# A change to a kernel

A Trainium2 kernel in raw Bass. Each change is traced through the code before it is run; then its result is given, and at the end why.

## The inputs

From the reference program:

~~~python
kernel_name = 'mk_adaln_attn_ffn_d1_seqx_r8_47e517'
~~~

The reference program's inputs, by name, type and shape:

~~~text
x: float32 [4, 256, 256]
fside_BxSxS_0: float32 [4, 256, 256]
cond_512: float32 [4, 64]
L0_cond_w: float32 [256]
L0_cond_u: float32 [256]
L0_attn_W_K: float32 [16, 128, 256]
L0_attn_W_Q: float32 [16, 128, 256]
L0_attn_W_V: float32 [16, 128, 256]
L0_attn_W_O: float32 [256, 2048]
L0_cond2_w: float32 [256]
L0_cond2_u: float32 [256]
L0_ffn_gate_w: float32 [8, 256]
L0_ffn_expert_w: float32 [8, 256, 256]
L0_ffn_expert_b: float32 [8, 256]
~~~

## The kernel

This version passes the check below. Parts that the changes do not touch are left out, as marked.

~~~python
import concourse.bass as bass
import concourse.mybir as mybir
from concourse.alu_op_type import AluOpType as ALU
ACT = mybir.ActivationFunctionType
AX = mybir.AxisListType
F32, F32R, U32 = mybir.dt.float32, mybir.dt.float32r, mybir.dt.uint32
P = 128
B, T, C = 4, 256, 256
TD = 64
H, DH = 16, 128
E = 8
CB = C // P
N = B * T
GROUPS, GH = 4, 4
TT = T // P
SLOT_Q, SLOT_K, SLOT_V, SLOT_O = range(4)
EXPERT_SLOTS = (SLOT_V, SLOT_Q, SLOT_K, SLOT_O)
# ... lines 18 to 21 left out
EXP_LIMIT = 10686474581524.463
BLOCKS = [(g, b) for b in range(B) for g in (0, 1)] + [(g, b) for g in (2, 3) for b in range(B)]
UNITS = GH * len(BLOCKS)
LAST_BLOCK = [max(i for i, (g, _) in enumerate(BLOCKS) if g == group) for group in range(GROUPS)]
CONDS = [(b, w) for w in (0, 1) for b in range(B)]
COND_START = (None, None, 5, 13, 21, 29, 37, 45)
COND_DVE, COND_ACT, COND_POOL = (13, 13), (9, 7), (5, 5)
# ... lines 29 to 39 stand in the diff
SHARES_ACT = (2, 3)
GATE_STEPS = 14
WARM = 5
def cond_base(n, per_kind):
    return sum(per_kind[CONDS[m][1]] for m in range(2 - n % 2, n, 2))
def build(nc, ctx, ap):
    def sb(name, shape, dt):
        return ctx.enter_context(nc.sbuf_tensor(name, shape, dt))
    def sem(name):
        return ctx.enter_context(nc.semaphore(name))
    xT = sb("xT", [P, B, CB, T], F32)
    fT = sb("fT", [P, B, CB, T], F32)
    wu = sb("wu", [P, 4, CB], F32)
    temb = sb("temb", [TD, B], F32)
    ones = sb("ones", [TD, P], F32)
    gate_w = sb("gate_w", [P, CB, E], F32)
    expert_b = sb("expert_b", [E, C], F32)
    identf = sb("identf", [P, P], F32)
    negmask = sb("negmask", [P, 2, P], F32)
    iota = sb("iota", [P, E], F32)
    tf = sb("tf", [P, B], F32)
    tdec = sb("tdec", [P, B], F32)
    tout = sb("tout", [P, B], F32)
    thalf = sb("thalf", [P, B], F32)
    ew = sb("ew", [P, 2, CB], F32)
    decay = sb("decay", [P, 2, CB, B], F32)
    rest = sb("rest", [P, 2, CB, B], F32)
    tiles = sb("tiles", [P, 2, 7, CB, T], F32)
    num2 = sb("num2", [P, B, CB, T], F32)
    y2 = sb("y2", [P, B, CB, T], F32)
    y_hi = sb("y_hi", [P, B, CB, T], F32R)
    y_lo = sb("y_lo", [P, B, CB, T], F32R)
    raw = sb("raw", [P, 4, CB, GH * DH], F32)
    w_hi = sb("w_hi", [P, 2, 4, CB, GH * DH], F32R)
    w_lo = sb("w_lo", [P, 2, 4, CB, GH * DH], F32R)
    qk = sb("qk", [P, 2, 2, 2 * T], F32R)
# ... lines 76 to 86 left out
    logit = sb("logit", [P, TT, E], F32)
    best = sb("best", [P, TT, E], F32)
    besti = sb("besti", [P, TT, E], U32)
    bestf = sb("bestf", [P, TT, E], F32)
# ... lines 91 to 95 left out
    gsec = sb("gsec", [P, TT, E], F32)
    gates = sb("gates", [P, B, TT, E], F32)
    acc = fT
    def ps(name):
        return ctx.enter_context(nc.psum_tensor(name, [P, 512], F32))
    psQK = [ps("psQK0"), ps("psQK1")]
    psV = ps("psV")
    psS = [ps("psS0"), ps("psS1")]
# ... lines 104 to 113 stand in the diff
    raw_v, raw_qk, raw_o = sem("raw_v"), sem("raw_qk"), sem("raw_o")
    consts, const_step, ones_set, tsummed = sem("consts"), sem("const_step"), sem("ones_set"), sem("tsummed")
    pre_dve, pre_act = sem("pre_dve"), sem("pre_act")
    f_dve, f_act = sem("f_dve"), sem("f_act")
    c_dve, c_act, c_pool = ([sem(f"c_{n}{k}") for k in range(2)] for n in ("dve", "act", "pool"))
    yhi_done, ylo_done = sem("yhi_done"), sem("ylo_done")
    whi_v, whi_qk, whi_o = sem("whi_v"), sem("whi_qk"), sem("whi_o")
    wlo_v, wlo_qk, wlo_o = sem("wlo_v"), sem("wlo_qk"), sem("wlo_o")
    qk_done, qk_hi_done, qk_ready = sem("qk_done"), sem("qk_hi_done"), sem("qk_ready")
    v_done, v_hi_done, v_ready = sem("v_done"), sem("v_hi_done"), sem("v_ready")
    scored, masked, maxed, exped, recipd, shared = (sem(n) for n in ("scored", "masked", "maxed", "exped", "recipd", "shared"))
    turned, pT_hi_done, pT_ready = sem("turned"), sem("pT_hi_done"), sem("pT_ready")
    pv_done, z_hi_done, z_ready = sem("pv_done"), sem("z_hi_done"), sem("z_ready")
    o_done, x_added = sem("o_done"), sem("x_added")
    tanh_done, y2_done, y2hi_done, y2lo_done = (sem(n) for n in ("tanh_done", "y2_done", "y2hi_done", "y2lo_done"))
# ... lines 129 to 134 stand in the diff
    def cols(t, b):
        return t[:, b]
    def halves(bank):
        return bank[:].rearrange("p (c n) -> p c n", c=2)
    f_ek, f_ekv, f_euk, f_eukv = (halves(bank) for bank in (psQK[0], psQK[1], psS[0], psT))
    f_xd, f_xn = [psV[:, 0:T], psS[1][:, 0:T]], [psZ[:, 0:T], psO[:, 0:T]]
    t0 = tiles[:, 0]
    f_e1 = t0[:, XD]
    def w_view(t, kind, part):
        if kind == "qk":
            return t[:, SLOT_Q:SLOT_K + 1, :, part * DH:(part + 1) * DH]
        return t[:, SLOT_V if kind == "v" else SLOT_O, part]
    PARTS = {"qk": GH, "v": 2, "o": 2}
# ... lines 148 to 152 left out
    def _(sp):
        def load_qk(g):
            if g:
                sp.wait_ge(wlo_qk, g * GH)
            sp.dma_start(raw[:, SLOT_Q:SLOT_K + 1], ap["weights"][g, :, SLOT_Q:SLOT_K + 1]).then_inc(raw_qk, 16)
        def load_v(g):
            if g:
                sp.wait_ge(wlo_v, g * 2)
            sp.dma_start(raw[:, SLOT_V], ap["weights"][g, :, SLOT_V]).then_inc(raw_v, 16)
        def load_o(g):
            if g:
                sp.wait_ge(wlo_o, g * 2)
            sp.dma_start(raw[:, SLOT_O], ap["weights"][g, :, SLOT_O]).then_inc(raw_o, 16)
        def load_f(lo, hi, landed):
            sp.dma_start(fT[:, lo:hi], ap["fT"][:, lo:hi]).then_inc(landed, 16)
        def load_x(lo, hi, landed):
            sp.dma_start(xT[:, lo:hi], ap["xT"][:, lo:hi]).then_inc(landed, 16)
        load_f(0, 1, in_f0)
        sp.wait_ge(in_f0, 16)
        load_qk(0)
        load_x(0, 1, in_x0)
        load_v(0)
# ... lines 175 to 185 stand in the diff
        for b in range(B):
            for t in range(TT):
                sp.wait_ge(expert_read, 8 * b + 6 + t + 1)
                sp.dma_start(ap["out"][(b * TT + t) * P:(b * TT + t + 1) * P, :], acc[:, b, t]).then_inc(stored, 16)
        sp.wait_ge(stored, 16 * B * TT)
    @block.gpsimd
    def _(pool):
        pool.memset(ones[:], 1.0).then_inc(ones_set, 1)
        pool.memset(identf[:], 0.0).then_inc(const_step, 1)
        pool.memset(negmask[:], 0.0).then_inc(const_step, 1)
        pool.wait_ge(const_step, 2)
        pool.affine_select(out=identf[:], in_=identf[:], compare_op=ALU.not_equal, fill=1.0, base=0,
                           pattern=[[-1, P]], channel_multiplier=1).then_inc(consts, 1)
        pool.affine_select(out=negmask[:, 1], in_=negmask[:, 1], compare_op=ALU.is_ge, fill=MASKED, base=0,
# ... lines 200 to 203 left out
        def refill(kind, g, part):
            hi, lo = {"v": (whi_v, wlo_v), "qk": (whi_qk, wlo_qk), "o": (whi_o, wlo_o)}[kind]
            pool.wait_ge(hi, g * PARTS[kind] + part + 1)
            pool.tensor_tensor(w_view(w_lo[:, g % 2], kind, part), w_view(raw, kind, part),
                               w_view(w_hi[:, g % 2], kind, part).bitcast(F32), ALU.subtract).then_inc(lo, 1)
        def products(n):
# ... lines 210 to 212 left out
            def ekv():
                pool.wait_ge(c_act[k], a0 + 1)
                pool.tensor_tensor(t[:, EKV], t[:, EK], f, ALU.mult).then_inc(c_pool[k], 1)
            def clamp():
                pool.wait_ge(c_act[k], a0 + 3)
                pool.tensor_scalar(t[:, EUK], t[:, EUK], EXP_LIMIT, None, ALU.min).then_inc(c_pool[k], 1)
            def den():
                pool.wait_ge(c_dve[k], d0 + 7)
                pool.wait_ge(c_pool[k], p0 + 2)
                pool.tensor_tensor(t[:, XD], t[:, EUK], t[:, GD], ALU.add).then_inc(c_pool[k], 1)
            def eukv():
                pool.wait_ge(c_dve[k], d0 + 5)
                pool.tensor_tensor(t[:, EKV], t[:, EUK], f, ALU.mult).then_inc(c_pool[k], 1)
            def num():
                pool.wait_ge(c_dve[k], d0 + 9)
                pool.wait_ge(c_pool[k], p0 + 4)
                pool.tensor_tensor(t[:, XN], t[:, GN], t[:, EKV], ALU.add).then_inc(c_pool[k], 1)
            return {"ekv": ekv, "clamp": clamp, "den": den, "eukv": eukv, "num": num, "y_low": lambda: y_low(n)}
        def shares(u):
# ... lines 232 to 234 left out
            pool.tensor_scalar(prob[:, k, P:3 * P], prob[:, k, P:3 * P], rsum[:, k, 1:2], None, ALU.mult).then_inc(shared, 1)
        def y_low(n):
            b, k = CONDS[n][0], n % 2
            pool.wait_ge(yhi_done, b)
            pool.tensor_tensor(cols(y_lo, b), tiles[:, k, XN], cols(y_hi, b).bitcast(F32), ALU.subtract).then_inc(ylo_done, 1)
        def y2_low(b):
            pool.wait_ge(y2hi_done, b + 1)
            pool.tensor_tensor(cols(y_lo, b), cols(y2, b), cols(y_hi, b).bitcast(F32), ALU.subtract).then_inc(y2lo_done, 1)
        work = {}
        def at(u, f, *args):
            work.setdefault(u, []).append((f, args))
# ... lines 246 to 268 left out
    def _(act):
        def refill(kind, g, part):
            landed, hi = {"v": (raw_v, whi_v), "qk": (raw_qk, whi_qk), "o": (raw_o, whi_o)}[kind]
            act.wait_ge(landed, g * 16 + 16)
            if g > 1:
                freed, per_block = {"v": (v_done, TT), "qk": (qk_done, GH), "o": (o_done, CB)}[kind]
                act.wait_ge(freed, per_block * (LAST_BLOCK[g - 2] + 1))
            act.activation(w_view(w_hi[:, g % 2], kind, part), w_view(raw, kind, part), ACT.Copy).then_inc(hi, 1)
        def scaled(x, w, c, b):
            return act.activation(x[:, 0:T - 1], x[:, 0:T - 1], ACT.Copy, scale=rest[:, w, c, b:b + 1])
        act.dma_start(temb[:], ap["temb"]).then_inc(in_temb, 16)
        act.dma_start(wu[:], ap["wu"]).then_inc(in_wu, 16)
        act.wait_ge(in_wu, 16)
        act.activation(ew[:], wu[:, 0:4:2], ACT.Exp).then_inc(pre_act, 1)
        act.wait_ge(pre_act, 1)
        act.activation(ew[:], ew[:], ACT.Exp, scale=-1.0).then_inc(pre_act, 1)
        act.wait_ge(tsummed, 1)
        act.activation(tf[:], ts, ACT.Exp, scale=-1.0).then_inc(pre_act, 1)
        act.wait_ge(f_dve, 1)
# ... lines 288 to 306 stand in the diff
            b, w = CONDS[n]
            k, d0, a0, p0 = n % 2, cond_base(n, COND_DVE), cond_base(n, COND_ACT), cond_base(n, COND_POOL)
            t = tiles[:, k]
            def exps():
                act.wait_ge(c_dve[k], d0 + 1)
                act.activation(t[:, EK], t[:, EK], ACT.Exp).then_inc(c_act[k], 1)
                for c in range(CB):
                    act.activation(t[:, EUK, c], fT[:, b, c], ACT.Exp,
                                   bias=wu[:, 2 * w + 1, c:c + 1]).then_inc(c_act[k], 1)
            def sxd():
                for c in range(CB):
                    act.wait_ge(c_dve[k], d0 + 2 + c)
                    scaled(t[:, XD, c], w, c, b).then_inc(c_act[k], 1)
            def sxn():
                for c in range(CB):
                    act.wait_ge(c_dve[k], d0 + 4 + c)
                    scaled(t[:, XN, c], w, c, b).then_inc(c_act[k], 1)
            def e1():
                act.wait_ge(landed_x(b), 16)
                act.wait_ge(c_dve[k], d0 + 3)
                act.wait_ge(c_pool[k], p0 + 1)
                act.activation(t[:, EK], cols(xT, b), ACT.Exp, scale=-1.0).then_inc(c_act[k], 1)
                act.wait_ge(c_act[k], a0 + 8)
                act.activation(t[:, EK], t[:, EK], ACT.Copy, bias=1.0).then_inc(c_act[k], 1)
            def yhi():
                act.wait_ge(c_dve[k], d0 + 13)
                act.activation(cols(y_hi, b), t[:, XN], ACT.Copy).then_inc(yhi_done, 1)
            return {"exps": exps, "sxd": sxd, "sxn": sxn, "e1": e1, "yhi": yhi}
        def tanh(b):
# ... lines 336 to 338 left out
            else:
                act.wait_ge(y2_done, b - 1)
            act.activation(tiles[:, b % 2, EK], cols(xT, b), ACT.Tanh, scale=0.5).then_inc(tanh_done, 1)
        def y2_high(b):
            act.wait_ge(y2_done, b + 1)
            act.activation(cols(y_hi, b), cols(y2, b), ACT.Copy).then_inc(y2hi_done, 1)
        def base_copy(b):
# ... lines 346 to 359 stand in the diff
                act.wait_ge(scored, u - 1)
            act.activation(qk_hi[:, u % 2], psQK[u % 2][:], ACT.Copy).then_inc(qk_hi_done, 1)
        def v_high(i, t):
            act.wait_ge(v_done, TT * i + t + 1)
            if i > 1:
                act.wait_ge(pv_done, GH * (i - 1))
            act.activation(v_hi[:, i % 2, t], psV[:], ACT.Copy).then_inc(v_hi_done, 1)
        def exps(u):
            k = u % 2
            for n, (q, lo, hi) in enumerate(((1, P, 3 * P), (0, 0, P))):
                act.wait_ge(maxed, 2 * u + n + 1)
                ins = act.activation(prob[:, k, lo:hi], prob[:, k, lo:hi], ACT.Exp, scale=-1.0,
                                     bias=ntop[:, k, q:q + 1], accum_out=ssum[:, k, q:q + 1])
            ins.then_inc(exped, 1)
        def shares(u):
            k = u % 2
            act.wait_ge(recipd, u + 1)
            act.activation(prob[:, k, 0:P], prob[:, k, 0:P], ACT.Copy, scale=rsum[:, k, 0:1])
            act.activation(prob[:, k, P:3 * P], prob[:, k, P:3 * P], ACT.Copy, scale=rsum[:, k, 1:2]).then_inc(shared, 1)
        def pT_high(u):
            act.wait_ge(turned, u + 1)
            if u > 1:
                act.wait_ge(pv_done, u - 1)
            act.activation(pT[:, u % 2, 0, P:4 * P], psT[:, 0:3 * P], ACT.Copy).then_inc(pT_hi_done, 1)
        def z_high(u):
            i, h = u // GH, u % GH
            act.wait_ge(pv_done, u + 1)
            if i > 1:
                act.wait_ge(o_done, CB * (i - 1))
            act.activation(z_hi[:, i % 2, h], psZ[:, 0:T], ACT.Copy).then_inc(z_hi_done, 1)
        work = {}
        def at(u, place, f, *args):
            work.setdefault((u, place), []).append((f, args))
        for n in range(1, len(CONDS)):
            pieces = cond(n)
            for name, (u, place) in (ACT_FIRST if n == 1 else ACT_PLACES).items():
                if name not in ("e1", "yhi") or CONDS[n][1] == 0:
                    at(u if n == 1 else COND_START[n] + u, place, pieces[name])
        for g, places in REFILL.items():
            for kind, part, u in places:
# ... lines 400 to 424 stand in the diff
            if h < TT and u:
                v_high(i, h)
            do(u, "M")
            if u + 2 < UNITS:
                qk_high(u + 2)
            if 2 <= u:
                z_high(u - 2)
            if u in SHARES_ACT:
                shares(u)
            if 1 <= u:
                pT_high(u - 1)
            do(u, "E")
        z_high(UNITS - 2)
# ... lines 438 to 443 stand in the diff
        gate_exp(2)
        y2_high(3)
        gate_exp(3)
        for b in (2, 3):
            gates_copy(b)
            base_copy(b)
    @block.vector
    def _(dve):
        dve.wait_ge(in_f0, 16)
        dve.tensor_scalar(t0[:, EK], cols(fT, 0), LIMIT, None, ALU.min).then_inc(f_dve, 1)
        dve.wait_ge(pre_act, 3)
        dve.tensor_scalar(tf[:], tf[:], 1.0, None, ALU.add).then_inc(pre_dve, 1)
        dve.wait_ge(pre_dve, 1)
        dve.reciprocal(tf[:], tf[:]).then_inc(pre_dve, 1)
        dve.wait_ge(pre_dve, 2)
        dve.tensor_scalar(tdec[:], tf[:], 0.5, 0.5, ALU.mult, ALU.add).then_inc(pre_dve, 1)
        dve.wait_ge(pre_dve, 3)
        for c in range(CB):
            dve.tensor_scalar(decay[:, 0, c], tdec[:], ew[:, 0, c:c + 1], None, ALU.mult).then_inc(pre_dve, 1)
        def dec(w, c, b):
            return decay[:, w, c, b:b + 1].to_broadcast([P, T])
        def forward(out, x, w, c, b):
            return dve.tensor_tensor_scan(out, dec(w, c, b), x, 0.0, ALU.mult, ALU.add)
        def backward(out, x, w, c, b):
            return dve.tensor_tensor_scan(out[:, ::-1], dec(w, c, b), x[:, ::-1], 0.0, ALU.mult, ALU.add)
        dve.wait_ge(pre_dve, 5)
        dve.wait_ge(f_act, 1)
# ... lines 471 to 482 stand in the diff
        for c in range(CB):
            dve.wait_ge(f_act, 4 + c)
            backward(t0[:, GD, c], f_xd[c], 0, c, 0).then_inc(f_dve, 1)
        dve.wait_ge(f_act, 3)
        dve.scalar_tensor_tensor(f_eukv, f_euk, EXP_LIMIT, cols(fT, 0), ALU.min, ALU.mult).then_inc(f_dve, 1)
# ... lines 488 to 499 stand in the diff
            dve.scalar_tensor_tensor(f_xd[c], f_xd[c], 1e-8, f_e1[:, c], ALU.max, ALU.mult).then_inc(f_dve, 1)
        def first_y(c):
            dve.tensor_tensor(f_xn[c], f_eukv[:, c], t0[:, GN, c], ALU.add).then_inc(f_dve, 1)
            dve.wait_ge(f_dve, 17 + 4 * c)
            dve.scalar_tensor_tensor(f_xn[c], f_xn[c], tout[:, 0:1], t0[:, GD, c], ALU.mult, ALU.mult).then_inc(f_dve, 1)
        def first_y_low(c):
            dve.wait_ge(f_act, 10 + c)
            dve.tensor_tensor(y_lo[:, 0, c], f_xn[c], y_hi[:, 0, c].bitcast(F32), ALU.subtract).then_inc(f_dve, 1)
        def cond(n):
            b, w = CONDS[n]
            k, d0, a0, p0 = n % 2, cond_base(n, COND_DVE), cond_base(n, COND_ACT), cond_base(n, COND_POOL)
            t, f = tiles[:, k], cols(fT, b)
            def clamp():
# ... lines 513 to 539 left out
            def den():
                dve.wait_ge(c_pool[k], p0 + 3)
                if w == 0:
                    dve.wait_ge(c_act[k], a0 + 9)
                    dve.scalar_tensor_tensor(t[:, XD], t[:, XD], 1e-8, t[:, EK], ALU.max, ALU.mult).then_inc(c_dve[k], 1)
# ... lines 545 to 549 left out
            def y():
                dve.wait_ge(c_pool[k], p0 + 5)
                dve.wait_ge(c_dve[k], d0 + 12)
                if w == 0:
                    dve.scalar_tensor_tensor(t[:, XN], t[:, XN], tout[:, b:b + 1], t[:, GD], ALU.mult, ALU.mult).then_inc(c_dve[k], 1)
                else:
                    dve.scalar_tensor_tensor(cols(num2, b), t[:, XN], thalf[:, b:b + 1], t[:, GD], ALU.mult, ALU.mult).then_inc(c_dve[k], 1)
            return {"min": clamp, "xd": xd, "xn": xn, "gd": gd, "gn": gn, "den": den,
                    "r0": lambda: recip(0), "r1": lambda: recip(1), "y": y}
        def y2_last(b):
# ... lines 560 to 562 left out
            dve.scalar_tensor_tensor(cols(y2, b), tiles[:, b % 2, EK], 1.0, cols(num2, b), ALU.add, ALU.mult).then_inc(y2_done, 1)
        def maxima(u):
# ... lines 565 to 568 left out
            dve.tensor_tensor(first_mask[:, k], psS[k][:, P:2 * P], negmask[:, 1], ALU.add).then_inc(masked, 1)
            dve.tensor_tensor_reduce(prob[:, k, P:3 * P], psS[k][:, 2 * P:4 * P], negmask[:].rearrange("p a n -> p (a n)"),
                                     -SCALE, HUGE, ALU.add, ALU.min, ntop[:, k, 1:2]).then_inc(maxed, 1)
            dve.wait_ge(masked, u + 1)
            dve.tensor_tensor_reduce(prob[:, k, 0:P], psS[k][:, 0:P], first_mask[:, k], -SCALE, HUGE,
                                     ALU.add, ALU.min, ntop[:, k, 0:1]).then_inc(maxed, 1)
# ... lines 575 to 577 left out
        def qk_low(u):
            dve.wait_ge(qk_hi_done, u + 1)
            dve.tensor_tensor(qk_lo[:, u % 2], psQK[u % 2][:], qk_hi[:, u % 2].bitcast(F32), ALU.subtract).then_inc(qk_ready, 1)
        def v_low(i, t):
            dve.wait_ge(v_hi_done, TT * i + t + 1)
            dve.tensor_tensor(v_lo[:, i % 2, t], psV[:], v_hi[:, i % 2, t].bitcast(F32), ALU.subtract).then_inc(v_ready, 1)
        def pT_low(u):
            k = u % 2
            dve.wait_ge(pT_hi_done, u + 1)
            dve.tensor_tensor(pT[:, k, 1, P:4 * P], psT[:, 0:3 * P], pT[:, k, 0, P:4 * P].bitcast(F32),
                              ALU.subtract).then_inc(pT_ready, 1)
        def z_low(u):
            i, h = u // GH, u % GH
            dve.wait_ge(z_hi_done, u + 1)
            dve.tensor_tensor(z_lo[:, i % 2, h], psZ[:, 0:T], z_hi[:, i % 2, h].bitcast(F32),
                              ALU.subtract).then_inc(z_ready, 1)
        def add_output(i):
            b = BLOCKS[i][1]
            dve.wait_ge(o_done, CB * (i + 1))
            dve.tensor_tensor(cols(xT, b), halves(psO), cols(xT, b), ALU.add).then_inc(x_added, 1)
        def gate_first(b):
            n = b * GATE_STEPS
# ... lines 600 to 606 stand in the diff
            dve.wait_ge(gate_step, n + 3)
            dve.tensor_tensor(gap[:], best[:, :, 1], best[:, :, 0], ALU.subtract).then_inc(gate_step, 1)
            for t in range(TT):
                dve.max_index(besti[:, t], best[:, t], logit[:, t]).then_inc(gate_step, 1)
            dve.wait_ge(gate_step, n + 6)
            dve.tensor_copy(bestf[:], besti[:]).then_inc(gate_step, 1)
        def gate_last(b):
            n = b * GATE_STEPS
            dve.wait_ge(gate_soft, b + 1)
            dve.tensor_scalar(gden[:], gexp[:], 1.0, None, ALU.add).then_inc(gate_step, 1)
            dve.wait_ge(gate_step, n + 8)
            dve.reciprocal(gw1[:], gden[:]).then_inc(gate_step, 1)
            dve.wait_ge(gate_step, n + 9)
            dve.tensor_tensor(gw2[:], gexp[:], gw1[:], ALU.mult).then_inc(gate_step, 1)
            dve.wait_ge(gate_step, n + 10)
            for t in range(TT):
                dve.tensor_scalar(gates[:, b, t], iota[:], bestf[:, t, 0:1], gw1[:, t:t + 1], ALU.is_equal, ALU.mult).then_inc(gate_step, 1)
                dve.tensor_scalar(gsec[:, t], iota[:], bestf[:, t, 1:2], gw2[:, t:t + 1], ALU.is_equal, ALU.mult).then_inc(gate_step, 1)
            dve.wait_ge(gate_step, n + GATE_STEPS)
            dve.tensor_tensor(gates[:, b], gates[:, b], gsec[:], ALU.add).then_inc(gates_done, 1)
        def add_experts(j):
            b, slot, t = j // 8, j // TT % 4, j % TT
            a = acc[:, b, t]
            dve.wait_ge(gates_done, b + 1)
            dve.wait_ge(expert_done, j + 1)
            if slot:
                dve.wait_ge(expert_read, j - TT + 1)
            else:
                dve.wait_ge(base_added, b + 1)
            for e in range(2):
# ... lines 637 to 642 stand in the diff
            work.setdefault((u, place), []).append((f, args))
        for n in range(1, len(CONDS)):
            pieces = cond(n)
            for name, (u, place) in (DVE_FIRST if n == 1 else DVE_PLACES).items():
                at(u if n == 1 else COND_START[n] + u, place, pieces[name])
# ... lines 648 to 662 stand in the diff
        dve.wait_ge(f_dve, 15)
# ... lines 664 to 671 stand in the diff
        for u in range(UNITS):
            maxima(u)
            do(u, "M")
            reciprocals(u)
            i, h = u // GH, u % GH
            if h < TT:
                v_low(i, h)
            if u + 2 < UNITS:
# ... lines 680 to 684 left out
            do(u, "E")
# ... lines 686 to 708 left out
    def _(pe):
        def three(out, pairs, first=True, last=True):
            n = len(pairs)
            for k, ((ah, al), (bh, bl)) in enumerate(pairs):
                pe.matmul(out, ah, bh, start=first and k == 0, stop=False)
                pe.matmul(out, ah, bl, start=False, stop=False)
                ins = pe.matmul(out, al, bh, start=False, stop=last and k == n - 1)
            return ins
        def both(hi, lo, *index):
            return hi[index], lo[index]
        ALL = slice(None)
# ... lines 720 to 724 left out
        def project_qk_half(u, c):
            (g, b), h = BLOCKS[u // GH], u % GH
            for j, slot in enumerate((SLOT_Q, SLOT_K)):
                ins = three(psQK[u % 2][:, j * T:(j + 1) * T],
                            [(both(w_hi, w_lo, ALL, g % 2, slot, c, slice(h * DH, (h + 1) * DH)),
                              both(y_hi, y_lo, ALL, b, c))], c == j == 0, c == j == CB - 1)
            return ins
        def project_qk(u):
            (g, b), h = BLOCKS[u // GH], u % GH
            pe.wait_ge(wlo_qk, g * GH + h + 1)
            y_waits(b)
            pe.wait_ge(qk_ready, u - 1)
# ... lines 737 to 752 stand in the diff
            if u > 1:
                pe.wait_ge(maxed, 2 * (u - 1))
            for q, part in enumerate((qk_hi, qk_lo)):
                pe.matmul(psS[k][:, 0:T], part[:, k, 0:P], qk[:, k, :, T:T + P], start=q == 0, stop=q == 1)
            three(psS[k][:, T:2 * T], [(both(qk_hi, qk_lo, ALL, k, slice(P, T)),
                                        both(qk_hi, qk_lo, ALL, k, slice(T, 2 * T)))]).then_inc(scored, 1)
        def turn(u):
            pe.wait_ge(shared, u + 1)
            if u:
                pe.wait_ge(pT_ready, u)
            for n, c in enumerate((2, 0, 1)):
                ins = pe.transpose(psT[:, n * P:(n + 1) * P], prob[:, u % 2, c * P:(c + 1) * P], identf[:])
            ins.then_inc(turned, 1)
        def values(u):
            i, h, k = u // GH, u % GH, u % 2
            pe.wait_ge(pT_ready, u + 1)
            pe.wait_ge(v_ready, TT * (i + 1))
            if u:
                pe.wait_ge(z_ready, u)
            three(psZ[:, 0:T],
                  [(both(v_hi, v_lo, ALL, i % 2, kb, slice(h * DH, (h + 1) * DH)),
                    (pT[:, k, 0, (1 - kb) * T:(2 - kb) * T], pT[:, k, 1, (1 - kb) * T:(2 - kb) * T]))
                   for kb in range(TT)]).then_inc(pv_done, 1)
        def output(i, c):
            g = BLOCKS[i][0]
            pe.wait_ge(wlo_o, 2 * (g + 1))
            pe.wait_ge(z_ready, GH * (i + 1))
            if i:
                pe.wait_ge(x_added, i)
            o_hi, o_lo = (t[:, g % 2, SLOT_O].rearrange("p c n -> p (c n)").rearrange("p (h n) -> p h n", h=GH) for t in (w_hi, w_lo))
# ... lines 783 to 851 stand in the diff
        pe.wait_ge(consts, 3 + E)
        pe.wait_ge(f_dve, 7)
        for n in range(WARM):
            for c in range(CB):
                pe.matmul(psQK[0][:, c * T:(c + 1) * T], identf[:], fT[:, 0, c], start=True, stop=True)
        pe.wait_ge(wlo_qk, 2)
# ... lines 858 to 907 stand in the diff
    def channels_first(a):
        return np.ascontiguousarray(a.reshape(B, T, CB, P).transpose(3, 0, 2, 1))
    def by_channel(a):
        return a.reshape(a.shape[0], CB, P).transpose(2, 1, 0)
    weights = np.empty((GROUPS + 1, P, 4, CB, GH * DH), np.float32)
    for slot, name in ((SLOT_Q, "L0_attn_W_Q"), (SLOT_K, "L0_attn_W_K"), (SLOT_V, "L0_attn_W_V")):
        w = inputs[name]
        for g in range(GROUPS):
            weights[g, :, slot] = by_channel(w[g * GH:(g + 1) * GH].reshape(GH * DH, C))
    wo = inputs["L0_attn_W_O"].reshape(C, GROUPS, GH, DH).transpose(1, 3, 2, 0)
    weights[:GROUPS, :, SLOT_O] = wo.reshape(GROUPS, P, CB, GH * DH)
    we = inputs["L0_ffn_expert_w"].reshape(4, 2, CB, P, C).transpose(0, 3, 2, 1, 4)
    for k, slot in enumerate(EXPERT_SLOTS):
        weights[GROUPS, :, slot] = we[k].reshape(P, CB, GH * DH)
    wu = np.stack([inputs[n].reshape(CB, P).T for n in ("L0_cond_w", "L0_cond_u", "L0_cond2_w", "L0_cond2_u")], 1)
# ... lines 923 to 944 left out
~~~

## The check

Each version is built for the chip and then run in the instruction-level simulator with its race detector on. The run must end, and the outputs must be finite and agree with the reference within bounds. A version can fail by a data race, a semaphore race, a deadlock, NaN or inf, wrong values, a read of memory that it has not written, or a refusal by the build. The simulator fills memory that was never written with NaN and refuses most reads of bytes that still belong to an earlier tile. The race detector takes semaphore waits and drains, with what follows from them, as order. Queue order serves between TensorE's matmuls and transposes, except in the row-tile case below; on another engine it does not order a compute instruction's write after an earlier compute instruction's read, whatever the distance. It also counts as data races, when nothing orders them, two engines on one PSUM bank and 32-partition quadrant, reads included; two matmuls from different row tiles of one tiling mode into one bank and quadrant; and two Pool instructions in which different Q7 cores both read or both write the same 16 partitions, the cores being counted from each operand's start partition. A wait on an engine's compute instruction covers its earlier compute instructions. Most reads of SBUF or PSUM bytes last written under another tensor's name are refused, padding included.

## Change 1, to the kernel above

~~~diff
--- before.py
+++ after.py
@@ -29,11 +29,11 @@
 DVE_PLACES = {"min": (-3, "E"), "xd": (0, "M"), "xn": (1, "M"), "gd": (2, "M"), "gn": (3, "M"), "den": (4, "M"),
               "r0": (5, "M"), "r1": (6, "M"), "y": (7, "M")}
 ACT_PLACES = {"exps": (-2, "E"), "sxd": (0, "E"), "sxn": (1, "E"), "e1": (2, "E"), "yhi": (7, "E")}
-POOL_PLACES = {"ekv": 0, "clamp": 2, "den": 3, "eukv": 4, "num": 5, "y_low": 8}
+POOL_PLACES = {"ekv": -1, "clamp": 2, "den": 3, "eukv": 4, "num": 5, "y_low": 8}
 DVE_FIRST = {"xd": (0, "M"), "xn": (0, "E"), "gd": (1, "M"), "gn": (1, "E"), "den": (2, "M"), "r0": (2, "E"), "r1": (3, "M"), "y": (4, "M")}
 ACT_FIRST = {"sxd": (0, "E"), "sxn": (1, "M"), "e1": (1, "E"), "yhi": (4, "E")}
 POOL_FIRST = {"ekv": 0, "clamp": 1, "den": 2, "eukv": 3, "num": 4, "y_low": 5}
-REFILL = {1: (("qk", 0, 0), ("qk", 1, 1), ("v", 0, 1), ("qk", 2, 2), ("v", 1, 2), ("qk", 3, 3), ("o", 0, 5), ("o", 1, 8)),
+REFILL = {1: (("qk", 0, -1), ("qk", 1, 0), ("v", 0, 1), ("qk", 2, 2), ("v", 1, 2), ("qk", 3, 3), ("o", 0, 5), ("o", 1, 8)),
           2: (("qk", 0, 25), ("qk", 1, 26), ("v", 0, 26), ("qk", 2, 27), ("v", 1, 27), ("qk", 3, 29), ("o", 0, 32), ("o", 1, 33)),
           3: (("qk", 0, 34), ("qk", 1, 35), ("qk", 2, 37), ("qk", 3, 40), ("v", 0, 41), ("v", 1, 42), ("o", 0, 43), ("o", 1, 45)),
           4: (("v", 0, 48), ("v", 1, 49), ("qk", 0, 50), ("qk", 1, 51), ("qk", 2, 52), ("qk", 3, 53), ("o", 0, 54), ("o", 1, 55))}
@@ -104,10 +104,10 @@
     psT = ps("psT")
     psZ = ps("psZ")
     psO = ps("psO")
-    psE = [psQK[1], psS[0], psS[1], psQK[0]]
-    psB = [psQK[0], psT, psZ, psO]
-    psG = psV
-    psL = [psV, psQK[0], psV, psV]
+    psE = [psQK[0], psQK[1], psS[0], psS[1]]
+    psB = psV
+    psG = psZ[0:E, T:2 * T]
+    psL = psT[:, 3 * P:3 * P + B * TT * E]
     ts = psO[:, 0:B]
     in_temb, in_wu, in_late = sem("in_temb"), sem("in_wu"), sem("in_late")
     in_f0, in_f1, in_f23, in_x0, in_x1, in_x23 = (sem(f"in_{n}") for n in ("f0", "f1", "f23", "x0", "x1", "x23"))
@@ -129,6 +129,7 @@
     logits_done, gate_step, gate_soft, gates_done = (sem(n) for n in ("logits_done", "gate_step", "gate_soft", "gates_done"))
     gT_done, gT_copied, based, base_added = (sem(n) for n in ("gT_done", "gT_copied", "based", "base_added"))
     expert_done, expert_half, expert_read, stored = (sem(n) for n in ("expert_done", "expert_half", "expert_read", "stored"))
+    last_half = sem("last_half")
     block = ctx.enter_context(nc.Block())
     EK, EUK, EKV, XD, XN, GD, GN = range(7)
     gatesT = tiles[0:E, 0, XD:XN + 1].rearrange("e i c n -> e (i c) n")
@@ -175,11 +176,14 @@
         load_f(1, 2, in_f1)
         load_o(0)
         load_x(1, 2, in_x1)
+        load_qk(1)
+        load_v(1)
         load_f(2, 4, in_f23)
+        load_o(1)
         load_x(2, 4, in_x23)
         sp.dma_start(gate_w[:], ap["gate_w"]).then_inc(in_late, 16)
         sp.dma_start(expert_b[:], ap["expert_b"]).then_inc(in_late, 16)
-        for g in range(1, GROUPS + 1):
+        for g in range(2, GROUPS + 1):
             load_v(g)
             load_qk(g)
             load_o(g)
@@ -288,19 +292,24 @@
         act.activation(f_ek, t0[:, EK], ACT.Exp).then_inc(f_act, 1)
         for c in range(CB):
             act.activation(f_euk[:, c], fT[:, 0, c], ACT.Exp, bias=wu[:, 1, c:c + 1]).then_inc(f_act, 1)
-        act.wait_ge(pre_dve, 9)
+        act.wait_ge(pre_dve, 2)
+        act.activation(tout[:], tf[:], ACT.Copy, scale=0.2, bias=0.8).then_inc(pre_act, 1)
+        act.activation(thalf[:], tf[:], ACT.Copy, scale=0.1, bias=0.4).then_inc(pre_act, 1)
+        act.wait_ge(pre_dve, 7)
         for c in range(CB):
             act.wait_ge(f_dve, 2 + c)
             scaled(f_xd[c], 0, c, 0).then_inc(f_act, 1)
         for c in range(CB):
             act.wait_ge(f_dve, 5 + c)
             scaled(f_xn[c], 0, c, 0).then_inc(f_act, 1)
+        refill("qk", 0, 0)
+        refill("qk", 0, 1)
         act.wait_ge(in_x0, 16)
         act.activation(f_e1, cols(xT, 0), ACT.Exp, scale=-1.0).then_inc(f_act, 1)
         act.wait_ge(f_act, 8)
         act.activation(f_e1, f_e1, ACT.Copy, bias=1.0).then_inc(f_act, 1)
-        for h in range(GH):
-            refill("qk", 0, h)
+        refill("qk", 0, 2)
+        refill("qk", 0, 3)
         for part in range(2):
             refill("v", 0, part)
         def cond(n):
@@ -346,14 +355,14 @@
             act.wait_ge(based, b + 1)
             if b == 0:
                 act.wait_ge(c_dve[1], cond_base(7, COND_DVE) + COND_DVE[1])
-            act.activation(acc[:, b], psB[b][:].rearrange("p (t n) -> p t n", t=TT),
+            act.activation(acc[:, b], psB[:].rearrange("p (t n) -> p t n", t=TT),
                            ACT.Copy).then_inc(base_added, 1)
         def gate_exp(b):
             act.wait_ge(gate_step, b * GATE_STEPS + 4)
             act.activation(gexp[:], gap[:], ACT.Exp).then_inc(gate_soft, 1)
         def gates_copy(b):
             act.wait_ge(gT_done, b + 1)
-            act.activation(gatesT[:, b], psG[0:E, T // 2:T // 2 + T], ACT.Copy).then_inc(gT_copied, 1)
+            act.activation(gatesT[:, b], psG, ACT.Copy).then_inc(gT_copied, 1)
         def qk_high(u):
             act.wait_ge(qk_done, u + 1)
             if u > 1:
@@ -400,25 +409,28 @@
                 at(u, "M" if u % GH < TT and g > 1 else "E", refill, kind, g, part)
         at(56, "E", tanh, 0)
         at(57, "E", y2_high, 0)
-        at(59, "E", gate_exp, 0)
+        at(58, "E", gate_exp, 0)
         at(60, "E", tanh, 1)
+        at(61, "E", gates_copy, 0)
         at(61, "E", y2_high, 1)
         at(62, "E", gate_exp, 1)
-        at(62, "E", gates_copy, 0)
-        at(63, "E", gates_copy, 1)
-        at(63, "E", base_copy, 0)
+        at(62, "E", base_copy, 0)
         def do(u, place):
             for f, args in work.get((u, place), ()):
                 f(*args)
-        for c in range(CB):
+        def first_y_high(c):
             act.wait_ge(f_dve, 18 + 4 * c)
             act.activation(y_hi[:, 0, c], f_xn[c], ACT.Copy).then_inc(f_act, 1)
+        first_y_high(0)
         for part in range(2):
             refill("o", 0, part)
+        first_y_high(1)
         qk_high(0)
         qk_high(1)
+        cond(1)["exps"]()
         v_high(0, 0)
-        cond(1)["exps"]()
+        act.wait_ge(pre_dve, 11)
+        do(-1, "E")
         for u in range(UNITS):
             i, h = u // GH, u % GH
             exps(u)
@@ -438,6 +450,7 @@
         pT_high(UNITS - 1)
         tanh(2)
         z_high(UNITS - 1)
+        gates_copy(1)
         y2_high(2)
         tanh(3)
         base_copy(1)
@@ -471,12 +484,11 @@
         for c in range(CB):
             forward(f_xd[c], f_ek[:, c], 0, c, 0).then_inc(f_dve, 1)
         dve.tensor_tensor(f_ekv, f_ek, cols(fT, 0), ALU.mult).then_inc(f_dve, 1)
-        for c in range(CB):
-            dve.tensor_scalar(decay[:, 1, c], tdec[:], ew[:, 1, c:c + 1], None, ALU.mult).then_inc(pre_dve, 1)
-        dve.wait_ge(pre_dve, 7)
-        dve.tensor_scalar(rest[:], decay[:], -1.0, 1.0, ALU.mult, ALU.add).then_inc(pre_dve, 1)
-        dve.wait_ge(pre_dve, 8)
-        dve.scalar_tensor_tensor(rest[:], decay[:], 1.0, rest[:], ALU.add, ALU.mult).then_inc(pre_dve, 1)
+        def rests(w):
+            dve.tensor_scalar(rest[:, w], decay[:, w], -1.0, 1.0, ALU.mult, ALU.add).then_inc(pre_dve, 1)
+            dve.wait_ge(pre_dve, 6 + 4 * w)
+            dve.scalar_tensor_tensor(rest[:, w], decay[:, w], 1.0, rest[:, w], ALU.add, ALU.mult).then_inc(pre_dve, 1)
+        rests(0)
         dve.wait_ge(f_dve, 4)
         for c in range(CB):
             forward(f_xn[c], f_ekv[:, c], 0, c, 0).then_inc(f_dve, 1)
@@ -488,12 +500,9 @@
         for c in range(CB):
             dve.wait_ge(f_act, 6 + c)
             backward(t0[:, GN, c], f_xn[c], 0, c, 0).then_inc(f_dve, 1)
-        dve.tensor_scalar(tout[:], tf[:], 0.2, 0.8, ALU.mult, ALU.add).then_inc(pre_dve, 1)
         for c in range(CB):
             dve.wait_ge(f_dve, 7 + c)
             dve.scalar_tensor_tensor(f_xd[c], f_euk[:, c], EXP_LIMIT, t0[:, GD, c], ALU.min, ALU.add).then_inc(f_dve, 1)
-        dve.wait_ge(pre_dve, 10)
-        dve.tensor_scalar(thalf[:], tout[:], 0.5, None, ALU.mult).then_inc(pre_dve, 1)
         dve.wait_ge(f_act, 9)
         for c in range(CB):
             dve.wait_ge(f_dve, 12 + c)
@@ -600,7 +609,7 @@
             dve.wait_ge(logits_done, b + 1)
             if b:
                 dve.wait_ge(gates_done, b)
-            dve.tensor_copy(logit[:].rearrange("p t e -> p (t e)"), psL[b][:, b * TT * E:(b + 1) * TT * E]).then_inc(gate_step, 1)
+            dve.tensor_copy(logit[:].rearrange("p t e -> p (t e)"), psL[:, b * TT * E:(b + 1) * TT * E]).then_inc(gate_step, 1)
             dve.wait_ge(gate_step, n + 1)
             for t in range(TT):
                 dve.max(best[:, t], logit[:, t]).then_inc(gate_step, 1)
@@ -637,6 +646,8 @@
                 part, g = psE[j % 4][:, e * C:(e + 1) * C], gates[:, b, t, 2 * slot + e:2 * slot + e + 1]
                 if e:
                     dve.wait_ge(expert_half, j + 1)
+                if e and j == 8 * B - 1:
+                    dve.wait_ge(last_half, 1)
                 dve.scalar_tensor_tensor(a, part, g, a, ALU.mult, ALU.add).then_inc(expert_read if e else expert_half, 1)
         work = {}
         def at(u, place, f, *args):
@@ -648,15 +659,16 @@
         for i in range(len(BLOCKS) - 2):
             at(GH * (i + 2), "M", add_output, i)
         at(57, "M", y2_last, 0)
-        at(59, "M", gate_first, 0)
-        at(60, "E", gate_last, 0)
+        at(58, "M", gate_first, 0)
+        at(59, "M", gate_last, 0)
         at(61, "M", y2_last, 1)
         at(62, "M", gate_first, 1)
-        at(62, "E", gate_last, 1)
+        at(63, "E", gate_last, 1)
         at(63, "E", add_experts, 0)
         def do(u, place):
             for f, args in work.get((u, place), ()):
                 f(*args)
+        dve.wait_ge(pre_act, 5)
         dve.wait_ge(f_dve, 14)
         dve.reciprocal(t0[:, GD, 0], f_xd[0]).then_inc(f_dve, 1)
         first_y(0)
@@ -664,8 +676,12 @@
         dve.reciprocal(t0[:, GD, 1], f_xd[1]).then_inc(f_dve, 1)
         first_y_low(0)
         first_y(1)
+        cond(1)["min"]()
+        for c in range(CB):
+            dve.tensor_scalar(decay[:, 1, c], tdec[:], ew[:, 1, c:c + 1], None, ALU.mult).then_inc(pre_dve, 1)
         first_y_low(1)
-        cond(1)["min"]()
+        dve.wait_ge(pre_dve, 9)
+        rests(1)
         dve.wait_ge(consts, 3 + E)
         qk_low(0)
         qk_low(1)
@@ -737,16 +753,18 @@
             for c in range(CB):
                 ins = project_qk_half(u, c)
             ins.then_inc(qk_done, 1)
+        def project_v_half(i, t, c):
+            g, b = BLOCKS[i]
+            return three(psV[:], [(both(y_hi, y_lo, ALL, b, c, slice(t * P, (t + 1) * P)),
+                                   both(w_hi, w_lo, ALL, g % 2, SLOT_V, c))], c == 0, c == CB - 1)
         def project_v(i, t):
             g, b = BLOCKS[i]
             pe.wait_ge(wlo_v, 2 * (g + 1))
             y_waits(b)
-            if TT * i + t:
-                pe.wait_ge(v_ready, TT * i + t)
-            if i == len(BLOCKS) - 1:
-                pe.wait_ge(gate_step, 1)
-            three(psV[:], [(both(y_hi, y_lo, ALL, b, c, slice(t * P, (t + 1) * P)),
-                            both(w_hi, w_lo, ALL, g % 2, SLOT_V, c)) for c in range(CB)]).then_inc(v_done, 1)
+            pe.wait_ge(v_ready, TT * i + t)
+            for c in range(CB):
+                ins = project_v_half(i, t, c)
+            ins.then_inc(v_done, 1)
         def scores(u):
             k = u % 2
             pe.wait_ge(qk_ready, u + 1)
@@ -783,69 +801,59 @@
             three(psO[:, c * T:(c + 1) * T], [(both(o_hi, o_lo, ALL, h, slice(c * P, (c + 1) * P)),
                                                both(z_hi, z_lo, ALL, i % 2, h)) for h in range(GH)]).then_inc(o_done, 1)
         def logits(b):
-            bank = psL[b]
             if b == 0:
                 pe.wait_ge(in_late, 32)
-                pe.wait_ge(v_ready, TT * (len(BLOCKS) - 1))
-            elif b == 1:
-                pe.wait_ge(qk_ready, UNITS - 1)
-            elif b == 2:
-                pe.wait_ge(gT_copied, 2)
-            else:
-                pe.wait_ge(gate_step, 2 * GATE_STEPS + 1)
             pe.wait_ge(y2_done, b + 1)
             for t in range(TT):
                 o = (b * TT + t) * E
                 for c in range(CB):
-                    ins = pe.matmul(bank[:, o:o + E], y2[:, b, c, t * P:(t + 1) * P], gate_w[:, c], start=c == 0, stop=c == CB - 1)
+                    ins = pe.matmul(psL[:, o:o + E], y2[:, b, c, t * P:(t + 1) * P], gate_w[:, c], start=c == 0, stop=c == CB - 1)
             ins.then_inc(logits_done, 1)
         def gates_turn(b):
             pe.wait_ge(gates_done, b + 1)
-            if b == 0:
-                pe.wait_ge(v_ready, TT * len(BLOCKS))
-            elif b == 1:
-                pe.wait_ge(gT_copied, 1)
-            elif b == 2:
-                pe.wait_ge(gate_step, 3 * GATE_STEPS + 1)
-            else:
-                pe.wait_ge(gT_copied, 3)
+            if b:
+                pe.wait_ge(gT_copied, b)
             for t in range(TT):
-                ins = pe.transpose(psG[0:E, (t + 1) * P:(t + 2) * P], gates[:, b, t], identf[:])
+                ins = pe.transpose(psG[:, t * P:(t + 1) * P], gates[:, b, t], identf[:])
             ins.then_inc(gT_done, 1)
         def base(b):
-            out = psB[b]
-            if b == 0:
-                pe.wait_ge(gate_step, GATE_STEPS + 1)
-            elif b == 1:
-                pe.wait_ge(pT_ready, UNITS)
-            elif b == 2:
-                pe.wait_ge(z_ready, UNITS)
+            if b:
+                pe.wait_ge(base_added, b)
+            else:
+                pe.wait_ge(v_ready, TT * len(BLOCKS))
             pe.wait_ge(x_added, 13 + b)
             pe.wait_ge(gT_copied, b + 1)
             for t in range(TT):
                 for c in range(CB):
-                    pe.matmul(out[:, t * C + c * P:t * C + (c + 1) * P], xT[:, b, c, t * P:(t + 1) * P], identf[:],
+                    pe.matmul(psB[:, t * C + c * P:t * C + (c + 1) * P], xT[:, b, c, t * P:(t + 1) * P], identf[:],
                               start=t == 0 and c == 0, stop=False, is_transpose=True)
             for t in range(TT):
-                ins = pe.matmul(out[:, t * C:(t + 1) * C], gatesT[:, b, t * P:(t + 1) * P], expert_b[:],
+                ins = pe.matmul(psB[:, t * C:(t + 1) * C], gatesT[:, b, t * P:(t + 1) * P], expert_b[:],
                                 start=False, stop=t == TT - 1)
             ins.then_inc(based, 1)
-        def experts(j):
-            b, slot, t = j // 8, j // TT % 4, j % TT
+        def expert_waits(j):
             if j > 3:
                 pe.wait_ge(expert_read, j - 3)
-            elif j == 0:
-                pe.wait_ge(qk_ready, UNITS)
+            elif j < 2:
+                pe.wait_ge(qk_ready, UNITS - 1 + j)
+            else:
+                pe.wait_ge(maxed, 2 * (UNITS - 3 + j))
+            if j == 0:
                 pe.wait_ge(wlo_v, 2 * (GROUPS + 1))
                 pe.wait_ge(wlo_qk, (GROUPS + 1) * GH)
                 pe.wait_ge(wlo_o, 2 * (GROUPS + 1))
-            elif j == 3:
-                pe.wait_ge(base_added, 1)
-            else:
-                pe.wait_ge(maxed, 2 * (UNITS + j - 2))
-            pe.wait_ge(y2lo_done, b + 1)
-            three(psE[j % 4][:], [(both(y_hi, y_lo, ALL, b, c, slice(t * P, (t + 1) * P)),
-                                   both(w_hi, w_lo, ALL, GROUPS % 2, EXPERT_SLOTS[slot], c)) for c in range(CB)]).then_inc(expert_done, 1)
+            pe.wait_ge(y2lo_done, j // 8 + 1)
+        def expert_cols(j, cols):
+            b, slot, t = j // 8, j // TT % 4, j % TT
+            return three(psE[j % 4][:, cols], [(both(y_hi, y_lo, ALL, b, c, slice(t * P, (t + 1) * P)),
+                                                both(w_hi, w_lo, ALL, GROUPS % 2, EXPERT_SLOTS[slot], c, cols)) for c in range(CB)])
+        def experts(j):
+            expert_waits(j)
+            expert_cols(j, ALL).then_inc(expert_done, 1)
+        def experts_by_halves(j):
+            expert_waits(j)
+            expert_cols(j, slice(0, C)).then_inc(expert_done, 1)
+            expert_cols(j, slice(C, 2 * C)).then_inc(last_half, 1)
         pe.wait_ge(ones_set, 1)
         pe.wait_ge(in_temb, 16)
         pe.matmul(ts, ones[:], temb[:], start=True, stop=True).then_inc(tsummed, 1)
@@ -858,50 +866,57 @@
         pe.wait_ge(f_dve, 20)
         project_qk_half(0, 0)
         project_qk_half(1, 0)
+        pe.wait_ge(wlo_v, 2)
+        project_v_half(0, 0, 0)
         y_waits(0)
         project_qk_half(0, 1).then_inc(qk_done, 1)
         project_qk_half(1, 1).then_inc(qk_done, 1)
-        project_v(0, 0)
+        project_v_half(0, 0, 1).then_inc(v_done, 1)
         for u in range(UNITS):
             i, h = u // GH, u % GH
             scores(u)
             if h < TT and u:
                 project_v(i, h)
             if u == UNITS - 2:
-                logits(1)
+                experts(0)
             if u + 2 < UNITS:
                 project_qk(u + 2)
             if u > 1:
                 values(u - 2)
             if u:
                 turn(u - 1)
+            if u == UNITS - 2:
+                experts(1)
+            if u == UNITS - 1:
+                experts(2)
             if h >= TT and i:
                 output(i - 1, h - TT)
-            if u == UNITS - 6:
+            if u == UNITS - 7:
                 logits(0)
+            if u == UNITS - 4:
+                gates_turn(0)
+            if u == UNITS - 3:
+                logits(1)
             if u == UNITS - 2:
-                experts(0)
-                gates_turn(0)
-            if u == UNITS - 1:
-                gates_turn(1)
                 base(0)
-                experts(1)
-        experts(2)
+        experts(3)
         values(UNITS - 2)
         turn(UNITS - 1)
-        experts(3)
+        experts(4)
         values(UNITS - 1)
-        experts(4)
+        gates_turn(1)
         experts(5)
         for c in range(CB):
             output(len(BLOCKS) - 1, c)
+        base(1)
+        experts(6)
         logits(2)
-        base(1)
         late = {8: [(logits, 3)], 9: [(gates_turn, 2)], 10: [(base, 2)], 12: [(gates_turn, 3)], 13: [(base, 3)]}
-        for j in range(6, 8 * B):
+        for j in range(7, 8 * B - 1):
             experts(j)
             for f, b in late.get(j, ()):
                 f(b)
+        experts_by_halves(8 * B - 1)
     return None
 def lay_out(inputs):
     import numpy as np
~~~

### Trace

1. Hunks in order.
- POOL_PLACES: `ekv` moves from 0 to -1. REFILL[1]: qk parts 0 and 1 move to units -1 and 0.
- PSUM: `psE` reordered; `psB = psV`; `psG = psZ[0:E, T:2*T]`; `psL = psT[:, 384:448]`.
- New semaphore `last_half`.
- SP: group 1 loads move earlier; the loop starts at g=2.
- ACT prologue: `tout` and `thalf` are written on ACT (`pre_act` 4, 5); the wait becomes `pre_dve` 7; qk refills are split.
- ACT `base_copy` and `gates_copy` read the new views.
- ACT placements change; `first_y_high`, `wait_ge(pre_dve, 11)` and `do(-1, "E")` are added.
- ACT tail: `gates_copy(1)` is added.
- DVE prologue: `rests(w)`; `tout` and `thalf` are removed.
- DVE `gate_first` reads `psL`; `add_experts` waits on `last_half`.
- DVE placements change; wait `pre_act` 5; `decay[:, 1]` moves later.
- PE: `project_v_half`; the bank waits of `logits` and the `v_ready` and `gate_step` waits of `gates_turn` are removed; `base`, the experts and the schedule change.

2. Constants. UNITS = 4·16 = 64, so u runs 0..63. A bank is 512 fp32 columns. `psL` has 64 columns, 384..447 of bank psT, on 128 partitions. `turn` writes `psT[:, 0:384]`, `pT_high` (ACT) and `pT_low` (DVE) read it. `psG` is columns 256..511 of bank psZ on partitions 0..7, which is quadrant 0. `values` writes `psZ[:, 0:T]`, `z_high` (ACT) and `z_low` (DVE) read it. The Trainium skill, page "PSUM — Partial Sum Buffer", states that two engines on one bank and quadrant collide even on disjoint columns, reads included, and that guarding goes by bank, not by address.

3. `pre_dve` count. DVE raises 1, 2, 3 (tf, reciprocal, tdec), 4, 5 (decay 0), 6, 7 (`rests(0)`), 8, 9 (decay 1), 10, 11 (`rests(1)`). `rests(0)` follows `wait_ge(pre_dve, 5)`, its inner wait is 6. For w=1 the inner wait is 10, after `wait_ge(pre_dve, 9)`. ACT waits 7 before `scaled(..., 0, c, 0)` and 11 before cond 4 onward uses `rest[:, 1]`. Each number matches its producer.

4. `tout`, `thalf`. ACT reads `tf` after `pre_dve` 2, the reciprocal. Does it race with ACT's own earlier write of `tf`? That write is `pre_act` 3, awaited by DVE before `pre_dve` 1. Values: 0.5·(0.2·tf + 0.8) = 0.1·tf + 0.4, as coded. DVE waits `pre_act` 5 before `first_y(0)` reads `tout`. Copy with a float bias already appears in `f_e1`; scale and bias are immediates of ACTIVATE, a legal form.

5. SP order. `load_qk(1)` waits `wlo_qk` 4, `load_v(1)` waits `wlo_v` 2, `load_o(1)` waits `wlo_o` 2. These need the group 0 refills, which sit in ACT's prologue and need only `raw_*` 16, `in_x0`, `f_dve`. None needs `in_f23`. The Pool order of refills, and whether Pool runs unit -1, lies in lines 246 to 268, which are left out.

6. `project_v_half(0, 0, 0)` writes psV early. psV held `f_xd[0]`, last read by the DVE reciprocal, count 16 of `f_dve`. PE has passed `wait_ge(f_dve, 20)`, which covers it, and count 20 is `first_y_low(0)`, so `y_lo[:, 0, 0]` is written. The interleaved groups are in banks psV, psQK0, psQK1, so no `start` clears another's bits.

7. `logits(0)` now runs at u = 57, into bank psT. PE order in that trip: `scores(57)`, `project_v(14,1)`, `project_qk(59)`, `values(55)`, `turn(56)`, `logits(0)`. `turn(56)` raises `turned` to 57. ACT `pT_high(56)` waits `turned` 57 and `pv_done` 55, then reads `psT[:, 0:3*P]`; DVE `pT_low(56)` follows on `pT_hi_done` 57 and raises `pT_ready` to 57.

8. Is `logits(0)` ordered against those two reads? Its waits are `in_late` 32 and `y2_done` 1. The last `pT_ready` wait on PE before it is 56, in `values(55)` and `turn(56)`, which covers `pT_low(55)` only. `y2_done` 1 comes from `y2_last(0)` at (57, "M") on DVE, after `maxima(57)`. The position of `pT_low` in the DVE loop is in lines 680 to 684, left out; it falls after `do(u, "M")`. `pT_low(56)` cannot precede `y2_last(0)`: that would put it in trip 56 or earlier, while `turn(56)` follows `scores(57)`, and ACT's printed `pT_high(u - 1)` issues `pT_high(56)` in trip 57 after `exps(57)`, which needs `maxima(57)`. So `y2_done` 1 does not cover it.

9. The other direction. `pT_high(56)` waits only on `turned` 57 and `pv_done` 55, both from PE instructions before `logits(0)`. Earlier ACT waits in trip 57: `exps(57)` on `maxed`, `qk_high(59)` on `qk_done` 60, `z_high(55)` on `pv_done` 56. All come from PE work ahead of `logits(0)`. Nothing puts the ACT read after the logits matmuls, nothing puts the matmuls after the read. PE write on psT columns 384..399 and ACT read on columns 0..383 share the bank in all four quadrants: a bank conflict in every schedule's ordering graph.

10. More of the same kind. `gate_first(0)` at (58, "M") reads `psL[:, 0:16]` on DVE after `logits_done` 1. `turn(57)` waits `shared` 58 and `pT_ready` 57. `shared` 58 follows `reciprocals(57)`, which precedes `gate_first(0)` on DVE; `pT_ready` 57 is from trip 57. So `turn(57)` writes bank psT unordered against that copy. `logits(1)` at u = 61 follows `turn(60)` and repeats step 9.

11. `gates_turn(0)` at u = 60 writes psZ quadrant 0 after `values(58)`, waiting only `gates_done` 1, raised at (59, "M"). `z_high(58)` waits `pv_done` 59 and reads `psZ[:, 0:T]` on all quadrants with no wait on `gT_done`. This is a second bank in conflict, three units later. `gates_copy(0)` at (61, "E") reads psZ while `values(60)` waits only `z_ready` 60.

12. Remaining places. `base(0)` into psV waits `v_ready` 32, the last `v_low`; `base(b)` waits `base_added` b, so psV reuse is guarded. `experts(0)` into psQK0 waits `qk_ready` 63, unit 62, the last user. `experts(1)` waits 64 for psQK1. `experts(2)` waits `maxed` 126, unit 62 on psS0; `experts(3)` waits 128. `experts(0)` at u = 62 needs `y2lo_done` 1, fed by `y2_high(0)` at unit 57; no cycle shows. In `experts_by_halves(31)`, DVE reads `psE[3][:, 0:256]` after `expert_done` 32 while PE writes columns 256..511 of that bank: one more conflict, at the very end.

13. Weighing. No printed operand is illegal: the transpose output `psG[:, t*P:(t+1)*P]` starts at partition 0. No printed wait forms a cycle; the unit -1 placement depends on unseen Pool lines. The first fault shown by printed lines is `logits(0)` writing bank psT against `pT_high(56)` and `pT_low(56)`, then psZ at unit 60, then the last expert. The run is expected to stop with a data race, a PSUM bank conflict.

Verdict before the run: it fails with a data race (chance of passing: 4 in 100).

### Result

The version failed with a data race.

~~~text
PsumBankConflict: PSUM bank conflict (core 0): Activation READ(psT) and the earlier PE WRITE(psT) both use PSUM bank 5, partitions 0-31, and nothing orders them: the earlier instruction is PE instruction #2024 and engine Activation is only synchronized with PE instructions through #2020.
Prior Instruction I-6025 :  PE Matmult out=[dt.float32@psT_set+392:[[512, 128], [1, 8]]] in=[dt.float32@gate_w_set+8:[[16, 128], [1, 8]], dt.float32@y2_set+384:[[2048, 128], [1, 128]]] start_tensor_calc=False stop_tensor_calc=True tile_size=(128, 128) tile_position=(0, 0)  update:S[logits_done]++1
Current Instruction I-1570 : ACT Activation wait:S[pv_done]>=55 out=[dt.float32r@pT_set+128:[[2048, 128], [1, 384]]] in=[dt.float32@psT_set:[[512, 128], [1, 384]], 0, 1, 0] func=ActivationFunctionType.Copy  update:S[pT_hi_done]++1
~~~

## Trying a fix

Step 9: I-6025, PE #2024, is the last `logits(0)` matmul (column 392 of `psT`); I-1570, waiting `pv_done` 55, is `pT_high(56)`, ordered only behind PE #2020. PE needs waits around each borrowed bank, including those of steps 10 to 12; `logits(3)` lacks one too.

~~~diff
--- before.py
+++ after.py
@@ -412,5 +412,5 @@
         at(58, "E", gate_exp, 0)
         at(60, "E", tanh, 1)
-        at(61, "E", gates_copy, 0)
+        at(60, "E", gates_copy, 0)
         at(61, "E", y2_high, 1)
         at(62, "E", gate_exp, 1)
@@ -779,4 +779,8 @@
             if u:
                 pe.wait_ge(pT_ready, u)
+            if u == UNITS - 7:
+                pe.wait_ge(gate_step, 1)
+            if u == UNITS - 3:
+                pe.wait_ge(gate_step, GATE_STEPS + 1)
             for n, c in enumerate((2, 0, 1)):
                 ins = pe.transpose(psT[:, n * P:(n + 1) * P], prob[:, u % 2, c * P:(c + 1) * P], identf[:])
@@ -788,4 +792,6 @@
             if u:
                 pe.wait_ge(z_ready, u)
+            if u == UNITS - 5:
+                pe.wait_ge(gT_copied, 1)
             three(psZ[:, 0:T],
                   [(both(v_hi, v_lo, ALL, i % 2, kb, slice(h * DH, (h + 1) * DH)),
@@ -804,4 +810,8 @@
             if b == 0:
                 pe.wait_ge(in_late, 32)
+            if b < 2:
+                pe.wait_ge(pT_ready, UNITS - 7 + 4 * b)
+            else:
+                pe.wait_ge(gate_step, (b - 1) * GATE_STEPS + 1)
             pe.wait_ge(y2_done, b + 1)
             for t in range(TT):
@@ -814,4 +824,6 @@
             if b:
                 pe.wait_ge(gT_copied, b)
+            else:
+                pe.wait_ge(z_ready, UNITS - 5)
             for t in range(TT):
                 ins = pe.transpose(psG[:, t * P:(t + 1) * P], gates[:, b, t], identf[:])
@@ -854,4 +866,5 @@
             expert_waits(j)
             expert_cols(j, slice(0, C)).then_inc(expert_done, 1)
+            pe.wait_ge(expert_half, j + 1)
             expert_cols(j, slice(C, 2 * C)).then_inc(last_half, 1)
         pe.wait_ge(ones_set, 1)
@@ -905,8 +918,8 @@
         experts(4)
         values(UNITS - 1)
+        experts(5)
+        for c in range(CB):
+            output(len(BLOCKS) - 1, c)
         gates_turn(1)
-        experts(5)
-        for c in range(CB):
-            output(len(BLOCKS) - 1, c)
         base(1)
         experts(6)
~~~

`psT` is handed over by `pT_ready` 57 and 61 and returned by `gate_step` 1 and 15; `psZ` by `z_ready` 59 and `gT_copied` 1, with `gates_copy(0)` moved before `z_high(59)` to avoid a cycle. `gates_turn(1)` follows the output's `z_ready` 64, and the last half waits `expert_half` 32. The main risk is deadlock: the DVE loop and tail are partly left out, and `experts(6)` now precedes `logits(2)`. A pass is more likely than not. Chance of passing: 77 in 100.

The patched version passed the check.

The run confirms that the waits order the checked accesses and that no deadlock follows, including where the forecast guessed at left-out DVE lines; it was not run on a chip. This is a cure. "`logits(3)` lacks one too" is unproven: `y2_done` 4 may cover it from DVE's left-out tail. For b = 2 the new `gate_step` 15 is redundant after `turn(61)`. `experts(6)` precedes `logits(2)` already in change 1; the patch does not move it. The last half gives up its overlap with DVE's first read.

## Why change 1 failed

The Trainium skill, page "PSUM — Partial Sum Buffer", gives the rule: accesses by two engines to one bank and quadrant must be ordered, even on disjoint columns. Before the change `logits(0)` wrote psV behind `v_ready` 30, `logits(1)` wrote psQK0 behind `qk_ready` 63, and `gates_turn(0)` wrote psV behind `v_ready` 32. Change 1 moved these writes to psT and psZ and dropped those waits without waiting for the new banks' last readers.

A chip is exposed too: that page reports a collision error and wrong reads when such accesses overlap; not run.

The trace in hindsight. Step 9 decided it, with the right pair, waits and columns. Its list of ACT's earlier waits in trip 57 is short: `v_high(14, 1)` waits `v_done` 30 and `pv_done` 52, `qk_high(59)` also waits `scored` 58, `z_high(55)` also waits `o_done` 24, and `maxed` is raised by DVE, not PE. None of these covers `logits(0)`.

Step 5 is false in "need only `raw_*` 16, `in_x0`, `f_dve`": ACT's prologue also waits `in_wu` 16, `tsummed` 1 and `pre_dve` 2 and 7.

Step 11 is false in "`values(60)` waits only `z_ready` 60": it also waits `pT_ready` 61 and `v_ready` 32. Neither covers `gates_copy(0)`, so the conflict stands.

Steps 8 and 10 placed `pT_low` in left-out lines by inference; step 5 left Pool's unit -1 open. The patched version keeps the unit -1 placements and the earlier group 1 loads, and its pass settles that neither hangs.

The first run stopped at one pair in psT, so the conflicts of steps 10 to 12 rest on reading the code; no run showed them alone.

To carry over. When a change packs a small PSUM result into spare columns of a bank that another engine reads or writes, list every access to that bank that shares a 32-partition quadrant with the new ones. For each pair on two different engines, find an order in one direction, by a semaphore wait or a drain or what follows from them; disjoint columns give no protection.
